# A change to a kernel

A Trainium2 kernel in raw Bass. Each change is traced through the code before it is run; then its result is given, and at the end why.

## The inputs

The reference program's inputs, by name, type and shape:

~~~text
L0_attn_x: float32 [4, 512, 256]
L0_attn_wq_codes: float32 [256, 2048]
L0_attn_wq_scales: float32 [8, 2048]
L0_attn_bq: float32 [2048]
L0_attn_wk_codes: float32 [256, 2048]
L0_attn_wk_scales: float32 [8, 2048]
L0_attn_bk: float32 [2048]
L0_attn_wv_codes: float32 [256, 2048]
L0_attn_wv_scales: float32 [8, 2048]
L0_attn_bv: float32 [2048]
L0_attn_wo_codes: float32 [2048, 256]
L0_attn_wo_scales: float32 [64, 256]
L0_attn_bo: float32 [256]
L0_ffn_W: float32 [256, 256]
L0_ffn_gate_w: float32 [8, 256]
L0_ffn_A: float32 [8, 16, 256]
L0_ffn_B: float32 [8, 256, 16]
L0_c: float32 [4, 256]
L0_wmod: float32 [256, 1536]
~~~

## The kernel

This version passes the check below. Parts that the changes do not touch are left out, as marked.

~~~python
import concourse.bass as bass
from concourse import mybir
from contextlib import ExitStack
def kernel_body(
    nc: bass.Bass,
    x: bass.AP,
    wq_codes: bass.AP,
    wq_scales: bass.AP,
    bq: bass.AP,
    wk_codes: bass.AP,
    wk_scales: bass.AP,
    bk: bass.AP,
# ... lines 13 to 25 left out
):
# ... lines 27 to 31 left out
    B, S, D = x.shape
    FEAT = wq_codes.shape[1]
    HD = 128
    P = 128
    PAIRS = FEAT // (2 * HD)
    PW = 2 * HD
    DC = D // P
    QT = S // P
    BLK = D // wq_scales.shape[0]
    NB = P // BLK
    SPB = 2
    SPP = SPB * B
    EXP, RANK = lora_a.shape[0], lora_a.shape[1]
    ER = EXP * RANK
    O = ffn_w.shape[0]
# ... lines 47 to 50 left out
    NT = B * QT
    SCORE_SCALE = float(HD) ** -0.5
    assert D == 256 and S == 512 and ER == P and B == 4
    with ExitStack() as ctx:
        def sb(name, shape, dt=f32):
            return ctx.enter_context(nc.sbuf_tensor(name, shape, dt))
        def sem(name):
            return ctx.enter_context(nc.semaphore(name))
        ident = sb("ident", [P, P])
        x_nat = sb("x_nat", [P, NT, D])
        hT_hi = sb("hT_hi", [P, DC, B * S], f32r)
        hT_lo = sb("hT_lo", [P, DC, B * S], f32r)
        hT32 = sb("hT32", [P, 2, S])
        z = sb("z", [P, 2, QT, D])
        y_acc = sb("y_acc", [P, NT, D])
        wmod_1 = y_acc[:, 0:(GA - SA) * P * DC // D].rearrange("p t d -> p (t d)").rearrange("p (c n) -> p c n", c=DC)
        w_hi = {m: sb(f"w{m}_hi", [P, 2, PW], f32r) for m in "qkvo"}
        w_lo = {m: sb(f"w{m}_lo", [P, 2, PW], f32r) for m in "qkvo"}
# ... lines 69 to 71 left out
        codes, scales = staged(0), staged(1)
        w32 = scales
        q_hi, q_lo = sb("q_hi", [P, S], f32r), sb("q_lo", [P, S], f32r)
        k_hi, k_lo = sb("k_hi", [P, S], f32r), sb("k_lo", [P, S], f32r)
        v_hi = sb("v_hi", [P, 2, QT, PW], f32r)
        v_lo = sb("v_lo", [P, 2, QT, PW], f32r)
        v32 = sb("v32", [P, 2, 2, PW])
        prob = sb("prob", [P, QT, S])
        G = P // 32
        pB = sb("pB", [P, 2, G, QT, QT, 32])
# ... lines 82 to 87 stand in the diff
        inv_sum = sb("inv_sum", [P, 4, QT])
        bv_wo = sb("bv_wo", [P, 2, D])
# ... lines 90 to 92 left out
        NH = FEAT // P
        VECS = 3 * NH + DC
        c_raw = sb("c_raw", [B * DC, P])
        vec_raw = sb("vec_raw", [VECS, P])
        vecT = sb("vecT", [P, VECS])
        bias = vecT[:, 0:3 * NH].rearrange("p (n h) -> p n h", n=3)
# ... lines 99 to 105 left out
        mv = sb("mv", [P, B, QT, 2])
        rstd = sb("rstd", [P, B, QT])
        var_eps = sb("var_eps", [P, B, QT])
        shift = var_eps
# ... lines 110 to 126 left out
        b_gb = [stage[:, 4 + b // 2, (b % 2) * O:(b % 2 + 1) * O] for b in range(B)]
# ... lines 128 to 133 stand in the diff
        iota8 = sb("iota8", [P, GT, EXP])
# ... lines 135 to 142 left out
        score_ps = [bank(f"score{i}") for i in range(QT)]
# ... lines 144 to 149 stand in the diff
            sem(n) for n in ("ld_c", "c_tr", "ld_vec", "vec_tr", "vec_ok", "ld_wmod", "ld_wmod2", "ld_ffn"))
        ld_x_first, ld_b = sem("ld_x_first"), sem("ld_b")
        ld_x = [sem(f"ld_x{b}") for b in range(B)]
        ld_w = {m: sem(f"ld_w{m}") for m in "qkvo"}
        c_exped, silu_step, mod_mm, mod_ok = (sem(n) for n in ("c_exped", "silu_step", "mod_mm", "mod_ok"))
        mod2_mm, guard_step, guard_ok, gbb_mm, gbb_ok = (
# ... lines 156 to 162 stand in the diff
        bias_ok = sem("bias_ok")
        ffn_tr, ffn_ev = sem("ffn_tr"), sem("ffn_ev")
        ln_step, ln_var, ln_rstd, z_ok = (sem(n) for n in ("ln_step", "ln_var", "ln_rstd", "z_ok"))
        h_tr, h_ev, h_hi, h_lo = (sem(n) for n in ("h_tr", "h_ev", "h_hi", "h_lo"))
        w_prod = {m: sem(f"w{m}_prod") for m in "qkvo"}
        wq_scaled = sem("wq_scaled")
        w_hi_ok = {m: sem(f"w{m}_hi_ok") for m in "qkvo"}
        w_ok = {m: sem(f"w{m}_ok") for m in "qkvo"}
        q_mm, q_hi_ok, q_ok = sem("q_mm"), sem("q_hi_ok"), sem("q_ok")
        k_mm, k_hi_ok, k_ok = sem("k_mm"), sem("k_hi_ok"), sem("k_ok")
        v_mm, v_ok, v_hi_ok, v_lo_ok = sem("v_mm"), sem("v_ok"), sem("v_hi_ok"), sem("v_lo_ok")
        s_mm, max_ok, exp_ok, inv_ok = (sem(n) for n in ("s_mm", "max_ok", "exp_ok", "inv_ok"))
        pB_ok, p_hi_ok, p_lo_ok = sem("pB_ok"), sem("p_hi_ok"), sem("p_lo_ok")
        p_land = [sem("p_land_even"), sem("p_land_odd")]
        o_mm, o_hi_ok, o_ok = sem("o_mm"), sem("o_hi_ok"), sem("o_ok")
        y_zero, y_mm, y_ok = sem("y_zero"), sem("y_mm"), sem("y_ok")
        yg_ok = [sem(f"yg_ok{b}") for b in range(B)]
        x1_ok, z2_tr, z2_ev = (sem(n) for n in ("x1_ok", "z2_tr", "z2_ev"))
        ag_mm, router_step, margin_ok, e2_ok, f_mm = (sem(n) for n in ("ag_mm", "router_step", "margin_ok", "e2_ok", "f_mm"))
        ag_ev, wmat_ok, wg_ok = sem("ag_ev"), sem("wmat_ok"), [sem(f"wg_ok{b}") for b in range(B)]
        hw_ok, hw_tr, hwT_ok, res_ok, stored = (sem(n) for n in ("hw_ok", "hw_tr", "hwT_ok", "res_ok", "stored"))
        mod_cols = wmod.rearrange("(c p) n -> p c n", p=P)
        CODES = dict(q=wq_codes, k=wk_codes, v=wv_codes, o=wo_codes)
        SCALES = dict(q=wq_scales, k=wk_scales, v=wv_scales, o=wo_scales)
        LDW = 16 * 3
        INPUT_AT = {1: 2, 3: 3}
        INPUT_BANKS = {0: score_ps[2:4], 1: o_ps, 2: o_ps, 3: (o_ps[0], ky_ps)}
# ... lines 190 to 198 left out
        def landed(p, s):
            return MOVED * (SPP // 2) * p + MOVED * (s // 2 + 1)
        def flat(v):
            return v.rearrange("p i k q -> p (i k q)")
        def turned(par, kt):
            return pT32[:, par, :, :, kt, :].rearrange("p a i q -> p i a q")
# ... lines 205 to 219 left out
        def split(t, kt):
            return t[:, kt].rearrange("p (i a q) -> p i a q", i=QT, a=G)
        block = ctx.enter_context(nc.Block())
        @block.sync
        def _(sp):
# ... lines 225 to 227 left out
            sp.dma_start(x_nat[:, 2:QT], first[:, 2:QT]).then_inc(ld_x[0], 16)
            sp.dma_start(wmod_1, mod_cols[:, :, 0:GA * P]).then_inc(ld_wmod, 16)
# ... lines 230 to 247 stand in the diff
            pair(0, first=True)
            with sp.Fori(1, PAIRS - 1) as p:
# ... lines 250 to 257 left out
        def _(pool):
# ... lines 259 to 268 left out
            def inverse_std(i):
# ... lines 270 to 275 left out
                if i >= B and i < 2 * B - 1:
                    pool.wait_ge(ln_rstd, i + 1)
                    pool.wait_ge(neg_ok, i - B + 1)
                    pool.tensor_tensor(shift[:, i % B], rstd[:, i % B], mv[:, i % B, :, 0], ALU.mult).then_inc(shift_ok, 1)
# ... lines 280 to 286 stand in the diff
                    cut, done = (slice(None), slice(None), slice(None)), p
                elif m == "o":
                    cut, done = (slice(None), j, slice(None)), 2 * p + j
                else:
                    cut, done = (slice(None), slice(None), slice(j * HD, (j + 1) * HD)), 2 * p + j
                pool.wait_ge(w_prod[m], p + 1)
# ... lines 293 to 308 stand in the diff
            def input_lo(b):
                for c in range(DC):
                    pool.wait_ge(h_hi, DC * b + c + 1)
                    pool.tensor_tensor(hT_lo[:, c, tokens(b)], hT32[:, c], hT_hi[:, c, tokens(b)].bitcast(f32),
                                       ALU.subtract).then_inc(h_lo, 1)
# ... lines 314 to 318 left out
            def prob_low(n, par, kts=range(QT)):
                for kt in kts:
# ... lines 321 to 326 stand in the diff
                pool.wait_ge(ga_ok, 2)
                pool.tensor_tensor(y_acc[:, b * QT:(b + 1) * QT], y_acc[:, b * QT:(b + 1) * QT],
                                   ga_row[:, b:b + 1].to_broadcast([P, QT, D]), ALU.mult).then_inc(yg_ok[b], 1)
# ... lines 330 to 338 left out
            def times_gb(b):
                pool.wait_ge(ffn_ev, 2)
                pool.wait_ge(gbb_ok, b // 2 + 1)
                pool.tensor_tensor(w_gb[b], wT[:, :, :], gb_row[:, b:b + 1].to_broadcast([P, DC, O]), ALU.mult).then_inc(wg_ok[b], 1)
                pool.tensor_tensor(b_gb[b], bT[:, :], gb_row[:, b], ALU.mult).then_inc(wg_ok[b], 1)
# ... lines 344 to 351 stand in the diff
                        normalise(3)
                    if first and s - 1 in INPUT_AT:
                        input_lo(INPUT_AT[s - 1])
# ... lines 355 to 360 stand in the diff
                        if not first:
                            pool.wait_ge(y_mm, DC * (n - 2))
                        parts("o", p, s - 1)
                    elif not last:
# ... lines 365 to 369 left out
                        elif s > 5:
# ... lines 371 to 375 left out
                            parts("q", p + 1, s - 6)
# ... lines 377 to 394 stand in the diff
                        pool.wait_ge(mod2_mm, 1)
# ... lines 396 to 402 stand in the diff
            pair(0, first=True)
            with pool.Fori(1, PAIRS - 1) as p:
# ... lines 405 to 407 left out
            def weighted_rows(b):
                g = (0, 0, 0, 1)[b]
                pool.wait_ge(wmat_ok, g + 1)
                rows = lora[b].rearrange("p t (e r) -> p (t e) r", e=EXP)
# ... lines 412 to 433 stand in the diff
                           bias=1.0).then_inc(mod_ok, 1)
            act.wait_ge(mod_ok, 2)
            def input_high(b, c, bank):
                act.wait_ge(h_tr, DC * b + c + 1)
                if b:
                    act.wait_ge(h_lo, DC * (b - 1) + c + 1)
                act.activation(hT32[:, c], bank[:, :], ACT.Identity, bias=modT[:, SA + c, b:b + 1],
                               scale=modT[:, CA + c, b:b + 1]).then_inc(h_ev, 1)
# ... lines 442 to 452 left out
            def v_out(count, par, half, bank=qv_ps):
                act.wait_ge(v_mm, count)
                ps = bank[:, :].rearrange("p (t f) -> p t f", t=2)
                act.activation(v_hi[:, par, 2 * half:2 * half + 2, :], ps, ACT.Copy).then_inc(v_hi_ok, 1)
# ... lines 457 to 465 stand in the diff
                    act.activation(split(pT_hi, kt), turned(par, kt), ACT.Copy).then_inc(p_hi_ok, 1)
            def rows_out(rows, i, bank, done):
                act.activation(rows[:, 2 * i:2 * i + 2], bank[:, :].rearrange("p (b d) -> p b d", b=2), ACT.Copy).then_inc(done, 1)
            def mod_columns(first, count):
# ... lines 470 to 479 stand in the diff
                act.activation(h2T[b][:, c], bank[:, :], ACT.Identity, bias=modT[:, SB + c, b:b + 1],
                               scale=modT[:, CB + c, b:b + 1]).then_inc(z2_ev, 1)
            def lora_out(b):
                if b == 0:
                    act.wait_ge(v_lo_ok, SPP * PAIRS)
                for u in range(2):
                    act.wait_ge(ag_mm, 2 * b + u + 1)
                    t = b * QT + 2 * u
                    act.activation(lora[b][:, 2 * u:2 * u + 2], ag_view(u)[:, :, 0:ER], ACT.Copy).then_inc(ag_ev, 1)
                    act.activation(logit[:, t:t + 2], ag_view(u)[:, :, ER:ER + EXP], ACT.Copy).then_inc(ag_ev, 1)
            q_high(1, 0)
            k_high(1, 0)
            def pair(p, first=False, last=False):
                for s in range(SPP):
# ... lines 494 to 521 left out
                    if last and s == 4:
# ... lines 523 to 525 left out
                        act.activation(agT[:, :, :], ky_ps[:, 0:DC * (ER + EXP)].rearrange("p (c o) -> p c o", c=DC),
# ... lines 527 to 532 stand in the diff
                    for i in range(QT):
# ... lines 534 to 540 left out
                    if first and s - 1 in INPUT_AT:
# ... lines 542 to 566 stand in the diff
                        act.wait_ge(bias_ok, p + 2)
# ... lines 568 to 595 left out
            def weighted_lora_out(b):
                act.wait_ge(hw_tr, b + 1)
                act.activation(hwT[b], hwT_bank(b)[:, :], ACT.Copy).then_inc(hwT_ok, 1)
# ... lines 599 to 612 stand in the diff
            odds(0)
# ... lines 614 to 619 left out
        def _(dve):
# ... lines 621 to 641 left out
            def statistics(b):
                for t in range(QT):
                    row_statistics(b, t)
                variances(b)
            def normalise(i):
# ... lines 647 to 654 stand in the diff
            def input_lo(b, c):
                dve.wait_ge(h_hi, DC * b + c + 1)
                dve.tensor_tensor(hT_lo[:, c, tokens(b)], hT32[:, c], hT_hi[:, c, tokens(b)].bitcast(f32),
                                  ALU.subtract).then_inc(h_lo, 1)
# ... lines 659 to 669 left out
            for t in range(QT):
                if t % 2 == 0:
# ... lines 672 to 691 stand in the diff
            def q_low(count, head):
# ... lines 693 to 695 left out
            def k_low(count, head):
# ... lines 697 to 705 stand in the diff
                if not first:
                    dve.wait_ge(bv_ok, 2 * p)
                for j in range(2):
                    bv_j = bias[:, 2, bass.ds(2 * p + j, 1)]
                    if first:
                        dve.tensor_scalar(bv_wo[:, j], w32["o"][:, j], bv_j, None, ALU.mult).then_inc(bv_ok, 1)
# ... lines 712 to 732 stand in the diff
                    h = 2 * p + s
# ... lines 734 to 738 left out
            def gate(b):
                dve.wait_ge(ga_ok, 2)
                dve.wait_ge(y_ok, QT * (SPP * (PAIRS - 1) + SPB * (b + 1)))
                dve.tensor_tensor(y_acc[:, b * QT:(b + 1) * QT], y_acc[:, b * QT:(b + 1) * QT],
                                  ga_row[:, b:b + 1].to_broadcast([P, QT, D]), ALU.mult).then_inc(yg_ok[b], 1)
# ... lines 744 to 754 stand in the diff
                    dve.tensor_tensor(split(pT_lo, kt), turned(par, kt), split(pT_hi, kt).bitcast(f32),
                                      ALU.subtract).then_inc(p_lo_dve, 1)
            def pair(p, first=False, last=False):
                for s in range(SPP):
                    n = SPP * p + s
# ... lines 760 to 765 left out
                    def inverse():
                        dve.wait_ge(exp_ok, QT * (n + 1))
                        dve.reciprocal(inv_sum[:, s % 4], row_sum[:, s % 2]).then_inc(inv_ok, 1)
                    def turn(i):
                        dve.wait_ge(exp_ok, QT * n + i + 1)
                        if i == 0 and not early:
                            dve.wait_ge(p_land[s % 2], landed(p, s - 2))
                        if i == QT - 1 and not early:
                            dve.wait_ge(p_lo_ok, QT * (n - 1))
                        dve.transpose(pB[:, s % 2, :, i].rearrange("p g k q -> p k g q"),
                                      prob[:, i].rearrange("p (k g q) -> p k g q", k=QT, g=G)).then_inc(pB_ok, 1)
                    made = INPUT_AT[s - 1] if first and s - 1 in INPUT_AT else None
                    maximum(0)
# ... lines 779 to 794 stand in the diff
                    if not end:
                        q_low(n + 2, head_slice(p, s + 1))
                    if s == 1:
# ... lines 798 to 810 stand in the diff
                        y_add(n - 2, batch_of(s - 2), (s - 2) % 4, first and s % 2 == 0)
# ... lines 812 to 855 left out
            def residual(b):
                for i in range(2 * b, 2 * b + 2):
                    dve.wait_ge(f_mm, i + 1)
                    dve.tensor_tensor(x_nat[:, 2 * i:2 * i + 2], f_banks[i][:, :].rearrange("p (t d) -> p t d", t=2),
# ... lines 860 to 873 stand in the diff
            dve.wait_ge(z2_tr, DC * 2)
# ... lines 875 to 881 left out
        def _(pe):
            def three(dst, a, b_, first, last):
                (a_hi, a_lo), (b_hi, b_lo) = a, b_
                pe.matmul(dst, a_hi, b_hi, start=first, stop=False)
                pe.matmul(dst, a_hi, b_lo, start=False, stop=False)
                return pe.matmul(dst, a_lo, b_hi, start=False, stop=last)
# ... lines 888 to 897 stand in the diff
            for j in range(SA, GA):
# ... lines 899 to 902 left out
            def transpose_input(b):
                pe.wait_ge(z_ok, QT * (b + 1))
                banks = INPUT_BANKS[b]
                for c in range(DC):
                    for t in range(QT):
# ... lines 908 to 915 stand in the diff
                return ins
            def project_v(b, half, bank=qv_ps):
                for t in range(2):
                    first = b * S + (2 * half + t) * P
                    for c in range(DC):
                        cut = (slice(None), c, slice(first, first + P))
# ... lines 922 to 945 stand in the diff
# ... lines 946 to 983 left out
            def ffn_input(b):
# ... lines 985 to 988 left out
                if b:
                    pe.wait_ge(ag_ev, QT * b)
# ... lines 991 to 997 stand in the diff
                for t in range(QT):
                    for c in range(DC):
                        ins = pe.matmul(ag_view(t // 2)[:, t % 2], h2T[b][:, c, t * P:(t + 1) * P], agT[:, c],
                                        start=(c == 0), stop=(c == DC - 1))
                    if t % 2:
                        ins.then_inc(ag_mm, 1)
            def f_tile(b, k):
                return f_banks[2 * b + k // 2][:, (k % 2) * D:(k % 2 + 1) * D]
            def dense(b, half):
                pe.wait_ge(wg_ok[b], 2)
                for k in range(2 * half, 2 * half + 2):
                    for c in range(DC):
                        ins = pe.matmul(f_tile(b, k), h2T[b][:, c, k * P:(k + 1) * P], w_gb[b][:, c],
                                        start=(c == 0 and k % 2 == 0), stop=False)
                ins.then_inc(dense_mm, 1)
            def lora_transpose(b):
                pe.wait_ge(hw_ok, b + 1)
                if b:
                    pe.wait_ge(hwT_ok, b)
                for t in range(QT):
                    ins = pe.transpose(hwT_bank(b)[:, t * P:(t + 1) * P], lora[b][:, t], ident[:, :])
                ins.then_inc(hw_tr, 1)
            def lora_add(b):
                pe.wait_ge(hwT_ok, b + 1)
                for k in range(QT):
                    ins = pe.matmul(f_tile(b, k), hwT[b][:, k * P:(k + 1) * P], b_gb[b], start=False, stop=(k % 2 == 1))
                    if k % 2:
                        ins.then_inc(f_mm, 1)
            def pair(p, first=False, last=False):
                for s in range(SPP):
# ... lines 1028 to 1044 left out
                    if not early:
# ... lines 1046 to 1049 left out
                            pe.wait_ge(gbb_ok, s - 1)
# ... lines 1051 to 1065 stand in the diff
                        if s == SPP - 1 or s == 0:
# ... lines 1067 to 1069 left out
                        project(qv_ps, "q", nxt % 2, batch_of(nxt)).then_inc(q_mm, 1)
# ... lines 1071 to 1077 stand in the diff
                        if first and s == 4:
# ... lines 1079 to 1088 left out
                    if not early:
# ... lines 1090 to 1094 left out
                        for t in range(QT):
# ... lines 1096 to 1101 stand in the diff
                        pe.wait_ge(q_ok, n + 2)
# ... lines 1103 to 1132 left out
            with pe.Fori(1, PAIRS - 1) as p:
# ... lines 1134 to 1174 stand in the diff
_OUTS = [((4, 512, 256), "float32")]
# ... lines 1176 to 1193 left out
~~~

## The check

Each version is built for the chip and then run in the instruction-level simulator with its race detector on. The run must end, and the outputs must be finite and agree with the reference within bounds. A version can fail by a data race, a semaphore race, a deadlock, NaN or inf, wrong values, a read of memory that it has not written, or a refusal by the build. The simulator fills memory that was never written with NaN and refuses most reads of bytes that still belong to an earlier tile. The race detector takes semaphore waits and drains, with what follows from them, as order. Queue order serves between TensorE's matmuls and transposes, except in the row-tile case below; on another engine it does not order a compute instruction's write after an earlier compute instruction's read, whatever the distance. It also counts as data races, when nothing orders them, two engines on one PSUM bank and 32-partition quadrant, reads included; two matmuls from different row tiles of one tiling mode into one bank and quadrant; and two Pool instructions in which different Q7 cores both read or both write the same 16 partitions, the cores being counted from each operand's start partition. A wait on an engine's compute instruction covers its earlier compute instructions. Most reads of SBUF or PSUM bytes last written under another tensor's name are refused, padding included.

## Change 1, to the kernel above

~~~diff
--- before.py
+++ after.py
@@ -82,6 +82,8 @@
         pT32 = sb("pT32", [P, 2, G, QT, QT, 32])
         pT_hi = sb("pT_hi", [P, QT, S], f32r)
         pT_lo = sb("pT_lo", [P, QT, S], f32r)
+        end_hi = hT_hi[:, 0].rearrange("p (k q) -> p k q", k=QT)
+        end_lo = hT_lo[:, 0].rearrange("p (k q) -> p k q", k=QT)
         o_hi, o_lo = sb("o_hi", [P, S], f32r), sb("o_lo", [P, S], f32r)
         neg_max = sb("neg_max", [P, QT])
         row_sum = sb("row_sum", [P, 2, QT])
@@ -128,6 +130,7 @@
         h2T_a = pB[:, 0].rearrange("p g i k q -> p (g i k q)").rearrange("p (b c s) -> p b c s", b=2, c=DC)
         h2T_b = prob[:, :, :].rearrange("p (b c) s -> p b c s", c=DC)
         h2T_0 = z[:, 0].rearrange("p t d -> p (t d)").rearrange("p (c s) -> p c s", c=DC)
+        z_2 = h2T_a[:, 0].rearrange("p c (t d) -> p (c t) d", d=D)
         h2T = [h2T_0, h2T_a[:, 1], h2T_b[:, 0], h2T_b[:, 1]]
         GROUPS = ((0, 1, 2), (3,))
         GT = 3 * QT
@@ -144,6 +147,8 @@
         qv_ps, ky_ps = bank("qv"), bank("ky")
         o_ps = [bank("o"), bank("y")]
         y_ps = [o_ps[1], score_ps[3]]
+        y_end = [score_ps[2], o_ps[0]]
+        end_ps = [*score_ps[0:3], qv_ps]
         f_banks = [*score_ps[0:2], *y_ps, score_ps[2], score_ps[0], o_ps[0], ky_ps]
         ident_0, ident_ok, iota_ok, half_ok = (sem(n) for n in ("ident_0", "ident_ok", "iota_ok", "half_ok"))
         ld_c, c_tr, ld_vec, vec_tr, vec_ok, ld_wmod, ld_wmod2, ld_ffn = (
@@ -156,7 +161,8 @@
             sem(n) for n in ("mod2_mm", "guard_step", "guard_ok", "gbb_mm", "gbb_ok"))
         ga_mm, ga_ok, bo_mm, bo_ok, bv_ok, ga_bo_ok = (
             sem(n) for n in ("ga_mm", "ga_ok", "bo_mm", "bo_ok", "bv_ok", "ga_bo_ok"))
-        zb_ok, shift_ok, p_lo_dve = sem("zb_ok"), sem("shift_ok"), sem("p_lo_dve")
+        zb_ok, shift_ok = sem("zb_ok"), sem("shift_ok")
+        end_tr, end_hi_ok, p_lo_dve = sem("end_tr"), sem("end_hi_ok"), sem("p_lo_dve")
         dense_mm, neg_ok = sem("dense_mm"), sem("neg_ok")
         xb_ok = [sem(f"xb_ok{b}") for b in range(B)]
         silu_ok = sem("silu_ok")
@@ -230,18 +236,19 @@
             def load_x(b):
                 sp.dma_start(x_nat[:, b * QT:(b + 1) * QT], x[b].rearrange("(t p) d -> p t d", p=P)).then_inc(ld_x[b], 16)
             load_weights(sp, "q", 0)
+            load_weights(sp, "k", 0)
+            load_x(1)
             load_weights(sp, "v", 0)
-            load_x(1)
+            load_x(2)
             load_weights(sp, "o", 0)
-            load_x(2)
             load_x(3)
             sp.dma_start(wmod_2, mod_cols[:, :, GA * P:MODS * P]).then_inc(ld_wmod2, 16)
             def pair(p, first=False, last=False):
-                for s in range(SPP):
+                for s in range(SPP - 1 if last else SPP):
                     n = SPP * p + s
                     par = s % 2
                     sp.wait_ge(pB_ok, QT * (n + 1))
-                    for a in range(G - 1 if last and s == SPP - 1 else G):
+                    for a in range(G):
                         for g in range(G):
                             sp.dma_start(flat(pT32[32 * g:32 * (g + 1), par, a]),
                                          flat(pB[32 * a:32 * (a + 1), par, g])).then_inc(p_land[par], 16)
@@ -280,7 +287,7 @@
             def product(m, p):
                 pool.wait_ge(ld_w[m], LDW * (p + 1))
                 if m == "q":
-                    pool.wait_ge(wq_scaled, p + 1)
+                    pool.wait_ge(wq_scaled, p)
                 pool.tensor_tensor(w32[m][:, :, :], codes[m][:, :, :], scales[m][:, :, :], ALU.mult).then_inc(w_prod[m], 1)
             def parts(m, p, j):
                 if m == "v":
@@ -293,16 +300,10 @@
                 pool.tensor_tensor(w_hi[m][cut], w32[m][cut], one[:, 0:1].to_broadcast([P, PW]) if m == "o" else ones[:, 0:1].to_broadcast([P, 2, HD if m in "qk" else PW]), ALU.mult).then_inc(w_hi_ok[m], 1)
                 pool.wait_ge(w_hi_ok[m], done + 1)
                 pool.tensor_tensor(w_lo[m][cut], w32[m][cut], w_hi[m][cut].bitcast(f32), ALU.subtract).then_inc(w_ok[m], 1)
-            inverse_std(0)
-            product("q", 0)
-            parts("q", 0, 0)
-            parts("q", 0, 1)
-            inverse_std(1)
-            product("v", 0)
-            parts("v", 0, 0)
             def normalise(b):
                 pool.wait_ge(ln_rstd, b + 1)
-                pool.wait_ge(h_tr, DC * (b - 1))
+                if b > 1:
+                    pool.wait_ge(h_tr, DC * (b - 1))
                 for t in range(QT):
                     pool.tensor_scalar(z[:, b % 2, t], x_nat[:, b * QT + t], mv[:, b, t, 0:1], rstd[:, b, t:t + 1],
                                        ALU.subtract, ALU.mult).then_inc(z_ok, 1)
@@ -321,6 +322,16 @@
                     pool.wait_ge(p_hi_ok, QT * n + kt + 1)
                     pool.tensor_tensor(split(pT_lo, kt), turned(par, kt), split(pT_hi, kt).bitcast(f32),
                                        ALU.subtract).then_inc(p_lo_ok, 1)
+            inverse_std(0)
+            parts("q", 0, 0)
+            product("k", 0)
+            parts("k", 0, 0)
+            parts("q", 0, 1)
+            product("v", 0)
+            parts("v", 0, 0)
+            inverse_std(1)
+            normalise(1)
+            parts("k", 0, 1)
             v_low(1, 0, 0)
             def gate(b):
                 pool.wait_ge(y_ok, QT * (SPP * (PAIRS - 1) + SPB * (b + 1)))
@@ -344,8 +355,6 @@
             def pair(p, first=False, last=False):
                 for s in range(SPP):
                     n = SPP * p + s
-                    if first and s == 0:
-                        input_lo(1)
                     if not (first and s == 0):
                         v_low(n + 1, batch_of(s) % 2, s % 2)
                     if first and s == 2:
@@ -355,6 +364,7 @@
                     if s == 0:
                         product("o", p)
                         if first:
+                            input_lo(1)
                             inverse_std(2)
                             normalise(2)
                     elif s < 3:
@@ -377,18 +387,19 @@
                             parts("k", p + 1, s - 6)
                     elif s == 3:
                         add_gated_bo(1)
+                        add_gated_bo(2)
                     elif s == 4:
                         gate(0)
+                        times_gb(0)
                     elif s == 5:
-                        add_gated_bo(2)
                         add_gated_bo(3)
+                        times_gb(1)
                     elif s == 6:
                         inverse_std(B)
                         gate(1)
-                        times_gb(0)
                     else:
-                        for b in range(1, B):
-                            times_gb(b)
+                        times_gb(2)
+                        times_gb(3)
                     if last and s == 2:
                         add_gated_bo(0)
                     if first and s == 3:
@@ -396,7 +407,7 @@
                         for u in range(2):
                             t = (B - 1) * QT + 2 * u
                             pool.memset(y_acc[:, t:t + 2], 0.0).then_inc(y_zero, 1)
-                    if not (first and s == 0):
+                    if not (first and s == 0 or last and s == SPP - 1):
                         prob_low(n - 1, (s - 1) % 2)
                     if first and s == 1:
                         inverse_std(3)
@@ -412,22 +423,25 @@
                 weights = wmat[:, b * QT:(b + 1) * QT].rearrange("p t e -> p (t e)")
                 pool.tensor_tensor(rows, rows, weights.unsqueeze(2).to_broadcast([P, QT * EXP, RANK]), ALU.mult).then_inc(hw_ok, 1)
             inverse_std(B + 1)
-            prob_low(N - 1, 1, range(2, QT))
+            gate(2)
+            pool.wait_ge(yg_ok[2], 1)
+            pool.wait_ge(xb_ok[2], 1)
+            rows = slice(2 * QT, 3 * QT)
+            pool.tensor_tensor(x_nat[:, rows], y_acc[:, rows], x_nat[:, rows], ALU.add).then_inc(x1_ok, 1)
             inverse_std(B + 2)
             inverse_std(B + 3)
             for b in range(B):
                 weighted_rows(b)
         @block.scalar
         def _(act):
+            for i, vec in enumerate((bq, bk, bv, bo)):
+                act.dma_start(vec_raw[i * NH:min((i + 1) * NH, VECS), :], vec.rearrange("(h p) -> h p", p=P)).then_inc(ld_vec, 16)
             act.wait_ge(c_tr, 1)
             act.activation(c_exp[:, :], o_ps[0][:, 0:B * DC], ACT.Exp, scale=-1.0).then_inc(c_exped, 1)
-            for i, vec in enumerate((bq, bk, bv, bo)):
-                act.dma_start(vec_raw[i * NH:min((i + 1) * NH, VECS), :], vec.rearrange("(h p) -> h p", p=P)).then_inc(ld_vec, 16)
-            load_weights(act, "k", 0)
             def scale_codes(p):
                 act.wait_ge(ld_w["q"], LDW * (p + 1))
+                act.wait_ge(w_prod["q"], p)
                 act.activation(codes["q"][:, :, :], codes["q"][:, :, :], ACT.Copy, scale=SCORE_SCALE).then_inc(wq_scaled, 1)
-            scale_codes(0)
             act.wait_ge(mod_mm, 1)
             act.activation(modT[:, SA:SA + DC], ky_ps[:, 0:DC * B].rearrange("p (j b) -> p j b", b=B), ACT.Copy).then_inc(mod_ok, 1)
             act.activation(modT[:, CA:CA + DC], ky_ps[:, DC * B:2 * DC * B].rearrange("p (j b) -> p j b", b=B), ACT.Copy,
@@ -457,9 +471,9 @@
                 if not (isinstance(count, int) and count <= 2):
                     act.wait_ge(v_lo_ok, count - 2)
                 act.activation(v32[:, half], ps, ACT.Copy).then_inc(v_ok, 1)
-            def o_high(count):
+            def o_high(count, bank=o_ps[0]):
                 act.wait_ge(o_mm, count)
-                act.activation(o_hi[:, :], o_ps[0][:, :], ACT.Copy).then_inc(o_hi_ok, 1)
+                act.activation(o_hi[:, :], bank[:, :], ACT.Copy).then_inc(o_hi_ok, 1)
             def prob_high(par, have):
                 act.wait_ge(p_land[par], have)
                 for kt in range(QT):
@@ -470,10 +484,8 @@
                 return ky_ps[:, first * B:(first + count) * B].rearrange("p (j b) -> p j b", b=B)
             def ffn_normalise(b):
                 act.wait_ge(shift_ok, b + 1)
-                if b == 2:
-                    act.wait_ge(dense_mm, 2)
                 for t in range(QT):
-                    act.activation(z[:, b % 2, t], x_nat[:, b * QT + t], ACT.Identity, bias=shift[:, b, t:t + 1],
+                    act.activation(z_2[:, t] if b == 2 else z[:, b % 2, t], x_nat[:, b * QT + t], ACT.Identity, bias=shift[:, b, t:t + 1],
                                    scale=rstd[:, b, t:t + 1]).then_inc(zb_ok, 1)
             def ffn_input_out(b, c, bank):
                 act.wait_ge(z2_tr, DC * b + (c + 1 if b else DC))
@@ -527,6 +539,7 @@
                                        ACT.Copy).then_inc(ffn_ev, 1)
                     if end:
                         ffn_input_out(0, 0, o_ps[0])
+                        ffn_input_out(0, 1, ky_ps)
                     if s == SPP - 1 and not last:
                         act.wait_ge(w_prod["v"], p + 2)
                         act.activation(w_hi["v"][:, :, :], w32["v"][:, :, :], ACT.Copy).then_inc(w_hi_ok["v"], 1)
@@ -542,25 +555,20 @@
                         input_high(INPUT_AT[s - 1], 1, INPUT_BANKS[INPUT_AT[s - 1]][1])
                     if last and s == SPP - 2:
                         ffn_normalise(0)
-                    if not early:
+                    if end:
+                        lora_out(0)
+                    elif not early:
                         o_high(n - 1)
                     if not end:
                         q_high(n + 2, (s + 1) % 2)
-                        if start:
-                            input_high(1, 0, INPUT_BANKS[1][0])
                         k_high(n + 2, (s + 1) % 2)
                         if start:
-                            input_high(1, 1, INPUT_BANKS[1][1])
-                    if end:
-                        ffn_input_out(0, 1, ky_ps)
+                            for c in range(DC):
+                                input_high(1, c, INPUT_BANKS[1][c])
                     if not start:
                         prob_high((s - 1) % 2, landed(p, s - 1))
                     if end:
-                        lora_out(0)
-                        act.wait_ge(pB_ok, QT * (n + 1))
-                        for g in range(G):
-                            act.dma_start(flat(pT32[32 * g:32 * (g + 1), s % 2, G - 1]),
-                                          flat(pB[32 * (G - 1):P, s % 2, g])).then_inc(p_land[s % 2], 16)
+                        o_high(n - 1)
                     if s == SPP - 2 and not last:
                         act.wait_ge(k_hi_ok, n + 2)
                         act.activation(bias_now[:, :], bias[:, 0:2, bass.ds(2 * p + 2, 2)], ACT.Copy).then_inc(bias_ok, 1)
@@ -599,14 +607,16 @@
             def ffn_input_high(b):
                 for c in range(DC):
                     ffn_input_out(b, c, (qv_ps, ky_ps)[c])
-            o_high(N - 1)
-            prob_high(1, landed(PAIRS - 1, SPP - 1))
+            for kt in range(QT):
+                act.wait_ge(end_tr, kt + 1)
+                act.activation(end_hi[:, kt], end_ps[kt][:, :], ACT.Copy).then_inc(end_hi_ok, 1)
             ffn_normalise(1)
+            o_high(N - 1, ky_ps)
+            act.wait_ge(y_mm, DC * (N - 1))
             o_high(N)
             ffn_input_high(1)
+            ffn_normalise(2)
             lora_out(1)
-            act.wait_ge(pB_ok, QT * N)
-            ffn_normalise(2)
             ffn_input_high(2)
             lora_out(2)
             ffn_input_high(3)
@@ -647,8 +657,9 @@
                 b = i % B
                 dve.wait_ge(ln_rstd, i + 1)
                 for t in range(QT):
-                    dve.tensor_scalar(z[:, b % 2, t], x_nat[:, b * QT + t], mv[:, b, t, 0:1], rstd[:, b, t:t + 1],
-                                      ALU.subtract, ALU.mult).then_inc(z_ok, 1)
+                    dve.scalar_tensor_tensor(out=z[:, b % 2, t], in0=x_nat[:, b * QT + t], scalar=mv[:, b, t, 0:1],
+                                             in1=rstd[:, b, t:t + 1].to_broadcast([P, D]), op0=ALU.subtract,
+                                             op1=ALU.mult).then_inc(z_ok, 1)
             def input_hi(b, c):
                 dve.wait_ge(h_ev, DC * b + c + 1)
                 dve.tensor_copy(hT_hi[:, c, tokens(b)], hT32[:, c]).then_inc(h_hi, 1)
@@ -672,20 +683,16 @@
                     dve.wait_ge((ld_x_first, ld_x[0])[t // 2], 16)
                 row_statistics(0, t)
             variances(0)
+            normalise(0)
+            dve.wait_ge(ld_w["q"], LDW)
+            dve.scalar_tensor_tensor(out=w32["q"][:, :, :], in0=codes["q"][:, :, :], scalar=SCORE_SCALE, in1=scales["q"][:, :, :],
+                                     op0=ALU.mult, op1=ALU.mult).then_inc(w_prod["q"], 1)
+            for c in range(DC):
+                input_hi(0, c)
+                input_lo(0, c)
             dve.wait_ge(vec_tr, 1)
             dve.tensor_copy(vecT[:, NH:VECS], o_ps[1][:, NH:VECS]).then_inc(vec_ok, 1)
             dve.tensor_scalar(vecT[:, 0:NH], o_ps[1][:, 0:NH], SCORE_SCALE, None, ALU.mult).then_inc(vec_ok, 1)
-            normalise(0)
-            for c in range(DC):
-                input_hi(0, c)
-                input_lo(0, c)
-            dve.wait_ge(ld_w["k"], LDW)
-            wk = (codes["k"], scales["k"], w32["k"])
-            dve.tensor_tensor(wk[2], wk[0], wk[1], ALU.mult).then_inc(w_prod["k"], 1)
-            dve.wait_ge(w_prod["k"], 1)
-            dve.tensor_copy(w_hi["k"][:, :, :], wk[2]).then_inc(w_hi_ok["k"], 2)
-            dve.wait_ge(w_hi_ok["k"], 2)
-            dve.tensor_tensor(w_lo["k"][:, :, :], wk[2], w_hi["k"][:, :, :].bitcast(f32), ALU.subtract).then_inc(w_ok["k"], 2)
             dve.wait_ge(vec_ok, 2)
             dve.wait_ge(ld_x[1], 16)
             statistics(1)
@@ -697,9 +704,9 @@
                 dve.wait_ge(k_hi_ok, count)
                 dve.scalar_tensor_tensor(out=k_lo[:, :], in0=ky_ps[:, :], scalar=bias[:, 1, head], in1=k_hi[:, :].bitcast(f32),
                                          op0=ALU.add, op1=ALU.subtract).then_inc(k_ok, 1)
-            def o_low(count):
+            def o_low(count, bank=o_ps[0]):
                 dve.wait_ge(o_hi_ok, count)
-                dve.tensor_tensor(o_lo[:, :], o_ps[0][:, :], o_hi[:, :].bitcast(f32), ALU.subtract).then_inc(o_ok, 1)
+                dve.tensor_tensor(o_lo[:, :], bank[:, :], o_hi[:, :].bitcast(f32), ALU.subtract).then_inc(o_ok, 1)
             def bv_through_wo(p):
                 dve.wait_ge(w_prod["o"], p + 1)
                 first = isinstance(p, int) and p == 0
@@ -712,21 +719,20 @@
                     else:
                         dve.scalar_tensor_tensor(out=bv_wo[:, j], in0=w32["o"][:, j], scalar=bv_j, in1=bv_wo[:, j],
                                                  op0=ALU.mult, op1=ALU.add).then_inc(bv_ok, 1)
-            def y_view(t):
-                return y_ps[t // 2][:, (t % 2) * D:(t % 2 + 1) * D]
-            def y_add(n, b, ring, fresh):
+            def y_view(t, banks):
+                return banks[t // 2][:, (t % 2) * D:(t % 2 + 1) * D]
+            def y_add(n, b, ring, fresh, banks=y_ps):
                 dve.wait_ge(inv_ok, n + 1)
                 for t in range(QT):
                     if t % 2 == 0:
                         dve.wait_ge(y_mm, DC * n + t // 2 + 1)
                     rows = y_acc[:, b * QT + t]
                     if fresh:
-                        dve.tensor_scalar(rows, y_view(t), inv_sum[:, ring, t:t + 1], None, ALU.mult).then_inc(y_ok, 1)
+                        dve.tensor_scalar(rows, y_view(t, banks), inv_sum[:, ring, t:t + 1], None, ALU.mult).then_inc(y_ok, 1)
                     else:
-                        dve.scalar_tensor_tensor(out=rows, in0=y_view(t), scalar=inv_sum[:, ring, t:t + 1], in1=rows,
+                        dve.scalar_tensor_tensor(out=rows, in0=y_view(t, banks), scalar=inv_sum[:, ring, t:t + 1], in1=rows,
                                                  op0=ALU.mult, op1=ALU.add).then_inc(y_ok, 1)
             q_low(1, slice(0, 1))
-            normalise(1)
             k_low(1, slice(0, 1))
             def head_slice(p, s):
                 if s < 0:
@@ -744,11 +750,9 @@
             def attended(b):
                 dve.wait_ge(yg_ok[b], 1)
                 dve.wait_ge(xb_ok[b], 1)
-                for u in range(2):
-                    t = b * QT + 2 * u
-                    dve.scalar_tensor_tensor(out=x_nat[:, t:t + 2], in0=y_acc[:, t:t + 2], scalar=1.0, in1=x_nat[:, t:t + 2],
-                                             op0=ALU.mult, op1=ALU.add).then_inc(x1_ok, 1)
-                dve.wait_ge(x1_ok, 2 * (b + 1))
+                rows = slice(b * QT, (b + 1) * QT)
+                dve.tensor_tensor(x_nat[:, rows], y_acc[:, rows], x_nat[:, rows], ALU.add).then_inc(x1_ok, 1)
+                dve.wait_ge(x1_ok, b + 1)
             def prob_low(n, par, kts):
                 for kt in kts:
                     dve.wait_ge(p_hi_ok, QT * n + kt + 1)
@@ -779,16 +783,20 @@
                     maximum(1)
                     maximum(2)
                     maximum(3)
-                    turn(0)
-                    turn(1)
-                    turn(2)
-                    turn(3)
-                    inverse()
-                    if start:
-                        input_hi(1, 0)
-                        input_hi(1, 1)
-                    if not early:
+                    if end:
+                        inverse()
+                        statistics(1)
+                        prob_low(n - 1, (s - 1) % 2, range(2))
                         o_low(n - 1)
+                        prob_low(n - 1, (s - 1) % 2, range(2, QT))
+                    else:
+                        turn(0)
+                        turn(1)
+                        turn(2)
+                        turn(3)
+                        inverse()
+                        if not early:
+                            o_low(n - 1)
                     if made:
                         input_hi(made, 0)
                         input_hi(made, 1)
@@ -798,13 +806,16 @@
                         bv_through_wo(p)
                     if not end:
                         k_low(n + 2, head_slice(p, s + 1))
+                    if start:
+                        input_hi(1, 0)
+                        input_hi(1, 1)
                     if early:
                         dve.wait_ge(ld_x[s + 2], 16)
                         statistics(s + 2)
                     if last and s in (4, 6):
                         attended((s - 4) // 2)
-                    if last and s in (5, 7):
-                        statistics((s - 5) // 2)
+                    if last and s == 5:
+                        statistics(0)
                     if first and s == 5:
                         dve.wait_ge(mod2_mm, 1)
                     if not early:
@@ -860,14 +871,19 @@
                                       x_nat[:, 2 * i:2 * i + 2], ALU.add).then_inc(res_ok, 1)
             dve.wait_ge(iota_ok, EXP)
             dve.wait_ge(v_lo_ok, N)
-            gate(2)
-            attended(2)
-            o_low(N - 1)
-            prob_low(N - 1, 1, range(2))
-            statistics(2)
+            def end_low(kt):
+                dve.wait_ge(end_hi_ok, kt + 1)
+                dve.tensor_tensor(end_lo[:, kt], end_ps[kt][:, :], end_hi[:, kt].bitcast(f32), ALU.subtract).then_inc(p_lo_dve, 1)
+            end_low(0)
+            end_low(1)
+            o_low(N - 1, ky_ps)
+            end_low(2)
+            end_low(3)
             y_add(N - 2, B - 1, 2, False)
             o_low(N)
-            y_add(N - 1, B - 1, 3, False)
+            dve.wait_ge(x1_ok, 3)
+            statistics(2)
+            y_add(N - 1, B - 1, 3, False, y_end)
             gate(B - 1)
             attended(B - 1)
             statistics(B - 1)
@@ -888,10 +904,6 @@
             pe.wait_ge(ident_ok, 1)
             pe.wait_ge(ld_c, 16)
             pe.transpose(o_ps[0][:, 0:B * DC], c_raw[:, :], ident[0:B * DC, 0:B * DC]).then_inc(c_tr, 1)
-            for i in range(20):
-                pe.transpose(score_ps[0][:, 0:P], ident[:, :], ident[:, :])
-            pe.wait_ge(ld_vec, 16 * 4)
-            pe.transpose(o_ps[1][:, 0:VECS], vec_raw[:, :], ident[0:VECS, 0:VECS]).then_inc(vec_tr, 1)
             pe.wait_ge(ld_wmod, 16)
             pe.wait_ge(silu_ok, 1)
             silu = c_silu[:, :].rearrange("p (b c) -> p c b", c=DC)
@@ -908,8 +920,12 @@
                         ins = pe.transpose(banks[c][:, t * P:(t + 1) * P], z[:, b % 2, t, c * P:(c + 1) * P], ident[:, :])
                     ins.then_inc(h_tr, 1)
             transpose_input(0)
-            def project(dst, m, j, b):
+            pe.wait_ge(ld_vec, 16 * 4)
+            pe.transpose(o_ps[1][:, 0:VECS], vec_raw[:, :], ident[0:VECS, 0:VECS]).then_inc(vec_tr, 1)
+            def project(dst, m, j, b, by_half=False):
                 for c in range(DC):
+                    if by_half:
+                        pe.wait_ge(h_lo, c + 1)
                     cut = (slice(None), c, slice(j * HD, (j + 1) * HD))
                     ins = three(dst[:, :], (w_hi[m][cut], w_lo[m][cut]),
                                 (hT_hi[:, c, tokens(b)], hT_lo[:, c, tokens(b)]), c == 0, c == DC - 1)
@@ -922,24 +938,33 @@
                         ins = three(bank[:, t * PW:(t + 1) * PW], (hT_hi[cut], hT_lo[cut]),
                                     (w_hi["v"][:, c], w_lo["v"][:, c]), c == 0, c == DC - 1)
                 return ins
-            pe.wait_ge(h_lo, DC)
             pe.wait_ge(w_ok["q"], 1)
-            project(qv_ps, "q", 0, 0).then_inc(q_mm, 1)
+            project(qv_ps, "q", 0, 0, True).then_inc(q_mm, 1)
             pe.wait_ge(w_ok["k"], 1)
             pe.wait_ge(mod_ok, 2)
             project(ky_ps, "k", 0, 0).then_inc(k_mm, 1)
-            def weighted(n, vpar, j, shared=False):
+            def weighted(n, vpar, j):
                 for kt in range(QT):
-                    if shared:
-                        pe.wait_ge((p_lo_dve, p_lo_ok)[kt // 2], (0, QT * n)[kt // 2] + kt % 2 + 1)
-                    else:
-                        pe.wait_ge(p_lo_ok, QT * n + kt + 1)
+                    pe.wait_ge(p_lo_ok, QT * n + kt + 1)
                     cut = (slice(None), vpar, kt, slice(j * HD, (j + 1) * HD))
                     ins = three(o_ps[0][:, :], (v_hi[cut], v_lo[cut]), (pT_hi[:, kt], pT_lo[:, kt]), kt == 0, kt == QT - 1)
                 ins.then_inc(o_mm, 1)
-            def out_project(t, j):
+            def weighted_end(j, bank, parts):
+                for kt in range(QT):
+                    pe.wait_ge(p_lo_dve, QT * j + kt + 1)
+                    cut = (slice(None), (B - 1) % 2, kt, slice(j * HD, (j + 1) * HD))
+                    ins = three(bank[:, :], (v_hi[cut], v_lo[cut]), (parts[0][:, kt], parts[1][:, kt]), kt == 0, kt == QT - 1)
+                ins.then_inc(o_mm, 1)
+            def end_transposes():
+                pe.wait_ge(exp_ok, QT * SPP * PAIRS)
+                pe.wait_ge(ag_ev, QT)
+                for kt in range(QT):
+                    for i in range(QT):
+                        ins = pe.transpose(end_ps[kt][:, i * P:(i + 1) * P], prob[:, i, kt * P:(kt + 1) * P], ident[:, :])
+                    ins.then_inc(end_tr, 1)
+            def out_project(t, j, banks=y_ps):
                 cut = (slice(None), slice(t * P, (t + 1) * P))
-                ins = three(y_ps[t // 2][:, (t % 2) * D:(t % 2 + 1) * D], (o_hi[cut], o_lo[cut]),
+                ins = three(banks[t // 2][:, (t % 2) * D:(t % 2 + 1) * D], (o_hi[cut], o_lo[cut]),
                             (w_hi["o"][:, j], w_lo["o"][:, j]), True, True)
                 if t % 2:
                     ins.then_inc(y_mm, 1)
@@ -991,7 +1016,8 @@
                 for c in range(DC):
                     bank = ((o_ps[0], ky_ps) if b == 0 else (qv_ps, ky_ps))[c]
                     for t in range(QT):
-                        ins = pe.transpose(bank[:, t * P:(t + 1) * P], z[:, b % 2, t, c * P:(c + 1) * P], ident[:, :])
+                        rows = z_2[:, t] if b == 2 else z[:, b % 2, t]
+                        ins = pe.transpose(bank[:, t * P:(t + 1) * P], rows[:, c * P:(c + 1) * P], ident[:, :])
                     ins.then_inc(z2_tr, 1)
             def lora_rows(b):
                 pe.wait_ge(z2_ev, DC * (b + 1))
@@ -1051,15 +1077,15 @@
                         if last and s == 4:
                             pe.wait_ge(ffn_ev, 2)
                         if end:
-                            pe.wait_ge(z2_ev, 1)
+                            pe.wait_ge(v_ok, n + 1)
+                            lora_rows(0)
                         if first and s - 1 in INPUT_AT:
                             pe.wait_ge(h_ev, DC * INPUT_AT[s - 1] + 1)
                         if not (first and s < 3):
                             pe.wait_ge(o_ok, n - 2)
                         weighted(n - 2, batch_of(s - 2) % 2, s % 2)
                     if end:
-                        pe.wait_ge(v_ok, n + 1)
-                        lora_rows(0)
+                        end_transposes()
                     if not end:
                         if first:
                             pe.wait_ge(h_lo, DC * (batch_of(nxt) + 1 if nxt else B))
@@ -1071,7 +1097,6 @@
                         if s == SPP - 1 or s == 0:
                             pe.wait_ge(w_ok["k"], 2 * p + (3 if s else 2))
                         if start:
-                            transpose_input(1)
                             pe.wait_ge(v_ok, 1)
                         if first and s == 2:
                             pe.wait_ge(mod_ok, 5)
@@ -1096,6 +1121,8 @@
                             if t == 2:
                                 pe.wait_ge(exp_ok, QT * (n + 1))
                             out_project(t, s % 2)
+                    if start:
+                        transpose_input(1)
                     if not end:
                         if s == SPP - 1:
                             pe.wait_ge(w_ok["v"], p + 2)
@@ -1134,41 +1161,42 @@
                 pair(p)
             pair(PAIRS - 1, last=True)
             N = SPP * PAIRS
+            weighted_end(0, ky_ps, (pT_hi, pT_lo))
             pe.wait_ge(o_ok, N - 2)
-            weighted(N - 2, (B - 1) % 2, 0)
-            dense(0, 0)
+            weighted_end(1, o_ps[0], (end_hi, end_lo))
             pe.wait_ge(o_ok, N - 1)
             pe.wait_ge(y_ok, QT * (N - 2))
             for t in range(QT):
                 out_project(t, 0)
-            weighted(N - 1, (B - 1) % 2, 1, shared=True)
+            ffn_input(1)
+            dense(0, 0)
+            pe.wait_ge(o_ok, N)
+            for t in range(QT):
+                out_project(t, 1, y_end)
             dense(0, 1)
-            ffn_input(1)
-            pe.wait_ge(o_ok, N)
+            lora_rows(1)
             pe.wait_ge(y_ok, QT * (N - 1))
-            for t in range(QT):
-                out_project(t, 1)
-            lora_rows(1)
+            dense(1, 0)
             ffn_input(2)
+            dense(1, 1)
             lora_rows(2)
+            ffn_input(3)
+            pe.wait_ge(y_ok, QT * N)
             dense(2, 0)
-            pe.wait_ge(y_ok, QT * N)
-            dense(1, 0)
-            dense(1, 1)
-            ffn_input(3)
             lora_rows(3)
+            dense(3, 0)
+            lora_transpose(0)
             pe.wait_ge(ag_ev, QT * B)
-            dense(3, 0)
             dense(3, 1)
-            lora_transpose(0)
+            lora_transpose(1)
             lora_add(0)
-            lora_transpose(1)
+            lora_transpose(2)
             lora_add(1)
-            pe.wait_ge(res_ok, 2)
+            pe.wait_ge(res_ok, 1)
             dense(2, 1)
-            for b in (2, 3):
-                lora_transpose(b)
-                lora_add(b)
+            lora_transpose(3)
+            lora_add(2)
+            lora_add(3)
 _INS = ["L0_attn_x", "L0_attn_wq_codes", "L0_attn_wq_scales", "L0_attn_bq", "L0_attn_wk_codes", "L0_attn_wk_scales",
         "L0_attn_bk", "L0_attn_wv_codes", "L0_attn_wv_scales", "L0_attn_bv", "L0_attn_wo_codes", "L0_attn_wo_scales",
         "L0_attn_bo", "L0_ffn_W", "L0_ffn_gate_w", "L0_ffn_A", "L0_ffn_B", "L0_c", "L0_wmod"]
~~~

### Trace

**Step 1. Hunks in order.**
- Names: `end_hi`, `end_lo` (views of `hT_hi[:, 0]`, `hT_lo[:, 0]`); `z_2` (half of `pB[:, 0]`); `y_end`, `end_ps`; semaphores `end_tr`, `end_hi_ok`.
- SP: k loads move here; the last pair sends no turning DMAs at s=7.
- Pool: `wq_scaled` threshold p; new opening order with `normalise(1)`; `input_lo(1)` after `product("o")`; `add_gated_bo`, `times_gb` moved; `prob_low` skipped at last s=7; Pool does gate and residual for batch 2.
- ACT: bias DMAs first; `scale_codes(0)` gone; `o_high` takes a bank; `z_2` for b=2; at `end`, `lora_out(0)`, `prob_high`, `o_high` in that order; new tail on `end_ps`.
- DVE: q product; vec copy later; `normalise` as `scalar_tensor_tensor`; one `x1_ok` per batch; at `end` no turns, but `prob_low`; new tail.
- PE: vec transpose later; `by_half`; `transpose_input(1)` later; at `end`, `lora_rows(0)` before `weighted(n - 2)`, then `end_transposes`; new tail order.

**Step 2. q and k parts at the start.** DVE raises `w_prod["q"]` to 1. Pool's `product("q", 1)` waits `wq_scaled >= 1`, which `scale_codes(1)` raises after `w_prod["q"] >= 1`, so the two incrementing engines are ordered. For k, `parts` with j=0 and j=1 give `w_ok["k"]` 1 and 2. PE waits 1 before `project(ky_ps, "k", 0, 0)` and `2 * p + 2` = 2 at s=0. The counts fit.

**Step 3. Can Pool's `normalise(1)` meet `z_ok >= 4` too early?** It waits `ln_rstd >= 2`, fed by `statistics(1)`, which stands after `normalise(0)` on DVE. Pool's increments therefore follow DVE's four. `transpose_input(1)` overwrites `o_ps[1]`, where the vec transpose sat; its `z_ok >= 8` comes through `statistics(1)`, behind `dve.wait_ge(vec_ok, 2)`. Whether ACT's first bias read waits on `vec_ok` stands in omitted lines.

**Step 4. `hT32` and the input banks for batch 1.** `input_high(1, c)` waits `h_lo >= c + 1`. `transpose_input(2)` reuses `o_ps`; its `z_ok` comes from Pool's `normalise(2)`, after `input_lo(1)`, which waited `h_hi` 4, itself after `h_ev` 4. The evacuation comes first.

**Step 5. `x1_ok`.** `attended(0)` and `attended(1)` give 1 and 2. Pool's increment follows `gate(2)`, whose `y_ok` threshold needs the y_add of step s=5, done on DVE at s=7 after `attended(1)` at s=6. `dve.wait_ge(x1_ok, 3)` has one meaning.

**Step 6. ACT at `end`, n = N-1.** What frees `pT_hi` for a new head? `prob_high` is printed in full: `act.wait_ge(p_land[par], have)`, then four activations into `split(pT_hi, kt)`. It has no wait on PE. In an ordinary step the order is `o_high(n - 1)`, then `prob_high`. `o_high(n - 1)` waits `o_mm >= n - 1`, which is raised by the last matmul of `weighted(n - 2)`, the previous reader of the single buffer `pT_hi`. For a middle step n=20: `o_mm >= 19` covers `weighted(18)`, then ACT writes head 19's parts. That wait is what separates the reader from the writer.

At `end` the branch is now `lora_out(0)`, `elif not early: o_high(n - 1)`. Then `prob_high(0, landed(p, 6))` runs, and only afterwards `o_high(N - 2)` with its `o_mm >= N - 2`. ACT's highest printed `o_mm` wait before the write is N-3, from step 6, which covers `weighted(N - 4)` only.

**Step 7. Does `lora_out(0)` replace the lost wait?** It waits `v_lo_ok >= N` and `ag_mm >= 1`, then 2. On PE at `end` the order is `pe.wait_ge(v_ok, n + 1)`, `lora_rows(0)`, `pe.wait_ge(o_ok, n - 2)`, `weighted(N - 3)`. Both `ag_mm` increments come from `lora_rows(0)`, before `weighted(N - 3)`. A wait on an engine's compute instruction covers its earlier compute instructions, not later ones, so `ag_mm` says nothing about that read. `v_lo_ok` N is Pool's `v_low`, fed by `v_ok` and v parts.

**Step 8. Other routes.** `p_land[0]` for s=6 follows `pB_ok`, that is DVE's turns of step 6. Their waits are `exp_ok`, `p_land` of s=4 and `p_lo_ok >= 4(N - 3)`, the split of head N-4. None depends on step 7's PE work. `end_transposes` follows `weighted(N - 3)` and ACT waits `end_tr` only after the pair. Could omitted ACT lines before `ffn_input_out(0, ...)` hold an `o_mm >= N - 2` wait? That would hang, since `lora_rows(0)` needs those `z2_ev` increments before `weighted(N - 3)`. The omitted lines of the exp loop cannot be read.

So PE reads `pT_hi[:, kt]` in `weighted(N - 3)` while ACT may write head N-2 into it: an unordered write after read. The overview in the Trainium skill says engines run in parallel and synchronise only through semaphores, and no semaphore stands here.

**Step 9. `pT_lo` likewise.** DVE's `prob_low(N - 2, 0, range(2))` waits only `p_hi_ok`, now itself free of `o_mm`, and stands before `o_low(N - 2)`. PE's `weighted(N - 3)` reads `pT_lo[:, 0]` and `[:, 1]` with nothing between. Slices kt=2,3 come after `o_low`, whose `o_hi_ok` wait does follow `o_mm`, so those two are ordered.

**Step 10. The rest of the tail.** `end_hi` overwrites `hT_hi[:, 0]` after `end_tr`, behind the last projections on PE. `weighted_end(1, ...)` waits `p_lo_dve` 5 to 8, freeing `end_ps`; `o_ok` N-2 frees `o_ps[0]`. `o_high(N)` has `y_mm >= DC * (N - 1)`. `y_end` is written after `o_ok` N, when `end_low(2)` and `o_low(N)` have read both banks. `dense(2, 1)` needs `score_ps[0]` read: `res_ok >= 1`. `z_2` overwrites `pB[:, 0]` after ACT's `p_land[0]` wait for s=6. No cycle of waits shows.

**Step 11. Weighing.** The moved `o_high` took the only `o_mm` wait away from before `prob_high`. The detector judges order by semaphores, so the overlap on `pT_hi`, then `pT_lo`, should be reported on any schedule. It is met in the last step, before any output could show wrong numbers. Forecast: a data race between ACT's `prob_high` and PE's `weighted(N - 3)`.

Verdict before the run: it fails with a data race (chance of passing: 7 in 100).

### Result

The version failed with a data race.

~~~text
RaceCondition: Single-core race (core 0)
WRITE(pT_hi) without proper synchronization with prior op READ(pT_hi) which is PE instruction #3875, but this WRITE is only synchronized with PE instructions through #3872.
Prior Instruction I-5492 :  PE Matmult out=[dt.float32@o_set:[[512, 128], [1, 512]]] in=[dt.float32r@pT_hi_set:[[2048, 128], [1, 512]], dt.float32r@v_lo_set+128:[[2048, 128], [1, 128]]] start_tensor_calc=False stop_tensor_calc=False tile_size=(128, 128) tile_position=(0, 0) 
Current Instruction I-2074 : ACT Activation wait:S[p_land_even]>=8192 out=[dt.float32r@pT_hi_set:[[2048, 128], [1, 512]]] in=[dt.float32@pT32_set:[[4096, 128], [128, 4], [512, 4], [1, 32]], 0, 1, 0] func=ActivationFunctionType.Copy  update:S[p_hi_ok]++1
~~~

## Trying a fix

Step 6 found it; step 9 names the follow-on race on `pT_lo`. PE #3875 is the kt=0 `v_lo` by `pT_hi` matmul of `weighted(N - 3)`. ACT I-2074 writes, synchronized only through PE #3872. `prob_high` needs the missing `o_mm >= n - 1` first; `p_hi_ok` then orders `pT_lo`.

~~~diff
--- before.py
+++ after.py
@@ -558,4 +558,5 @@
                     if end:
                         lora_out(0)
+                        act.wait_ge(o_mm, n - 1)
                     elif not early:
                         o_high(n - 1)
~~~

The wait covers the last matmul of `weighted(N - 3)`, so ACT's write to `pT_hi` follows it, and DVE's `prob_low` follows through `p_hi_ok`. PE reaches that `o_mm` value before `end_transposes`, the first printed place needing `lora_out(0)`; its split comes from Pool's step s=6, so no cycle of waits shows. Later PE increments are ordered after the counted one. The remaining risk is a second fault in the tail or in left-out lines such as `ag_view` and `hwT_bank`. Chance of passing: 84 in 100.

The patched version failed with a data race.

~~~text
PsumBankConflict: PSUM bank conflict (core 0): PE WRITE(qv) and the earlier Activation READ(qv) both use PSUM bank 4, partitions 0-31, and nothing orders them: the earlier instruction is Activation instruction #1004 and engine PE is only synchronized with Activation instructions through #1002. Two engines may not access one 2048-byte PSUM bank within the same 32-partition quadrant at the same time, reads included and whether or not their bytes overlap (here partitions 0-127 on Activation and 0-127 on PE): the bank is one single-ported RAM per partition and the hardware does not arbitrate. On trn2 the NEFF runs to completion and NRT reports TRAINIUM_NC_ERROR_TYPE_PSUM_COLLISION (NRT_EXEC_COMPLETED_WITH_ERR, code 1004), a colliding read can return corrupted data and a colliding Activation or DVE write is mostly dropped; measured for every pairing of a PE write, an Activation read or write and a DVE read or write in one block, clean across quadrants and across banks. Order the two with a semaphore wait, or put them on different banks. (neuron-cc's scheduler fences such pairs, in a pass 
~~~

### A second try, on top of the first

The first fault is gone; another, which it hid, now shows. PE writes `qv` while PE is ordered only through Activation #1002; #1004 is Activation's read. The message is cut at its end. The change put `lora_transpose(0)` before `pe.wait_ge(ag_ev, QT * B)`. Its bank is likely `qv_ps`, the only one of eight outside `f_banks`. `lora_rows(3)` waits only `z2_ev` 8, and `hw_ok` 1 likely needs only the logits of batches 0 to 2. If #1002 is the activation of `odds(0)`, #1003 and #1004 are the `lora` and `logit` copies of `lora_out(3)` at u=0. A repair can put `ag_ev` 16 before that transpose. Swapping the two lines does it and keeps `dense(3, 0)` early. The earlier printed reuses of `qv_ps` have their waits.

~~~diff
--- before.py
+++ after.py
@@ -1187,6 +1187,6 @@
             lora_rows(3)
             dense(3, 0)
+            pe.wait_ge(ag_ev, QT * B)
             lora_transpose(0)
-            pe.wait_ge(ag_ev, QT * B)
             dense(3, 1)
             lora_transpose(1)
~~~

`ag_ev` 16 covers all four copies of `lora_out(3)`, so the transpose into the bank follows both `qv_ps` reads. PE has issued `lora_rows(3)` by then, and before the change the wait also stood ahead of this transpose, so no cycle is expected. The risk left is `hwT_bank(1)` to `hwT_bank(3)`, which are left out: `lora_transpose(2)` now precedes the `res_ok` wait, itself lowered to 1, and would race if it used a score bank. Chance of passing: 77 in 100.

The patched version passed the check.

The runs confirm that each race went after its wait; no chip ran the patched version. It cures both faults. It gives up the overlap of `prob_high` with `weighted(N - 3)`, and of `lora_transpose(0)` with `lora_out(3)`. The second try guessed at left-out lines for the bank of `hwT_bank(0)`, for `ag_view` and for what `hw_ok` needs. The message bears out `qv`, but does not name the transpose. The swap puts only `lora_transpose(0)` behind the `ag_ev` wait, so the run that passed points to that transpose as the write. That #1004 is a copy of `lora_out(3)` stays inferred.

## Why change 1 failed

The deciding rule, from the check and the Trainium skill's overview, is that nothing orders two engines but semaphores, or the drains that the check also takes as order. Before the change, `o_high(n - 1)` stood in front of `prob_high(...)`, and its `o_mm >= N - 2` covered the last read. The overview calls unsynchronised access to the same memory a real hazard, so a chip could read overwritten probabilities (not run).

For the second fault the rule, from the check and the Trainium skill's PSUM page, is that two engines may not use one bank and quadrant unordered, reads included. Before the change, `pe.wait_ge(ag_ev, QT * B)` stood ahead of `lora_transpose(0)` and covered the copies of `lora_out(3)`. The page says that such a collision raises an error and that colliding readers mostly get wrong data.

The trace in hindsight. For the first fault step 6 decided it, and step 7 showed that `ag_mm` precedes the read. Their counts hold: `o_mm >= N - 3` covers `weighted(N - 4)`, and `QT * (n - 1)` at n = N-2 is 4(N - 3). Step 8 left ACT's omitted exp-loop lines open; the first message settles that they give no order past #3872. Step 7's account of `v_low` rests on left-out lines. The `pT_lo` race of step 9 is in no message and was not run alone; in the patched version `p_hi_ok` carries the order of `o_mm` to DVE. Step 10 looked at the tail without taking up the move of `lora_transpose(0)` ahead of the `ag_ev` wait, where the second fault lay, by the swap that removed it; the first fault hid it in the run.

To carry over. When an evacuation is moved behind the write of a reused buffer, check whether its wait was also what ordered that buffer's previous reader, and whether any wait left in front covers an instruction issued after that read. When a write is moved ahead of a wait, ask the same of the bank that it fills.
